# A change to a kernel

A Trainium2 kernel in raw Bass. Each change is traced through the code before it is run; then its result is given, and at the end why.

## The inputs

From the reference program:

~~~python
kernel_name = 'mk_vit_tower_postln_d1_tok_img256_r4_991035'
~~~

The reference program's inputs, by name, type and shape:

~~~text
x: float32 [16, 3, 128, 128]
L0_tok_conv_w: float32 [64, 3, 16, 16]
L0_tok_conv_b: float32 [64]
L0_tok_ln_w: float32 [64]
L0_tok_ln_b: float32 [64]
L0_tok_qkv_w: float32 [192, 64]
L0_tok_qkv_b: float32 [192]
L0_tok_proj_w: float32 [64, 64]
L0_tok_proj_b: float32 [64]
L0_tok_ff_w1: float32 [256, 64]
L0_tok_ff_b1: float32 [256]
L0_tok_ff_w2: float32 [64, 256]
L0_tok_ff_b2: float32 [64]
L0_attn_Wq: float32 [64, 64]
L0_attn_bq: float32 [64]
L0_attn_Wk: float32 [64, 64]
L0_attn_bk: float32 [64]
L0_attn_Wv: float32 [64, 64]
L0_attn_bv: float32 [64]
L0_attn_beta: float32 [2]
L0_ffn_ln1_w: float32 [64]
L0_ffn_ln2_w: float32 [64]
L0_ffn_wq: float32 [64, 64]
L0_ffn_wk: float32 [32, 64]
L0_ffn_wv: float32 [32, 64]
L0_ffn_wo: float32 [64, 64]
L0_ffn_router_w: float32 [8, 64]
L0_ffn_w1: float32 [8, 170, 64]
L0_ffn_w2: float32 [8, 64, 170]
L0_ffn_w3: float32 [8, 170, 64]
~~~

## The kernel

This version passes the check below. Parts that the changes do not touch are left out, as marked.

~~~python
import math
from contextlib import ExitStack
import concourse.bass as bass
from concourse import mybir
ALU = mybir.AluOpType
ACT = mybir.ActivationFunctionType
AX = mybir.AxisListType.X
F32 = mybir.dt.float32
F32R = mybir.dt.float32r
BF16 = mybir.dt.bfloat16
P = 128
B, C, IMG, PATCH = 16, 3, 128, 16
GRID = IMG // PATCH
N = GRID * GRID
D = 64
HALF = 64
COLS = B * N * D // P
HC = COLS // 2
KCH = C * PATCH * PATCH // P
# ... lines 20 to 23 left out
FH, FHD, FKV = 4, 16, 2
NE, HID = 8, 170
REST = HID - P
PER_REST = P // REST
RESTS = -(-NE // PER_REST)
CH = RESTS + NE
UPBUF = 3
def experts_of(chunk):
    if chunk < RESTS:
        return range(chunk * PER_REST, min((chunk + 1) * PER_REST, NE))
    return range(chunk - RESTS, chunk - RESTS + 1)
DOWN_AT = [D * n for n in range(CH + 1)]
EPS = 1e-5
EPS_RMS = 1e-6
XW = 2 * COLS + D
# ... lines 39 to 50 left out
    at = 0
# ... lines 52 to 56 left out
def build(nc, x0, x1, pack_a, pack_b, pack_c, pack_d, pack_e, out):
    with ExitStack() as ctx:
        def sb(name, shape, dt=F32):
            return ctx.enter_context(nc.sbuf_tensor(name, shape, dt))
        made = {}
        def sem(name):
            if name not in made:
                made[name] = ctx.enter_context(nc.semaphore(name))
            return made[name]
        idle_bf = sb("idle_bf", [P, 512], BF16)
        PS = ctx.enter_context(nc.psum_tensor("PS", [P, 8, 512], F32))
# ... lines 68 to 70 left out
        up_w = sb("up_w", [P, 2 * CH * P])
# ... lines 72 to 74 left out
        def a(name):
            return A[:, columns(PACK_A, name)]
        def b(name):
            return Bp[:, columns(PACK_B, name)]
        def c(name):
            return Cp[:, columns(PACK_C, name)]
        shared_x = sb("shared_x", [P, KCH * XW])
        shared_f = sb("shared_f", [P, 4 * COLS])
# ... lines 83 to 85 left out
        kf = sb("kf", [P, COLS])
        emb = kf
        means = sb("means", [P, DOWN_AT[CH] // D])
        squares = sb("squares", [P, COLS])
        normed = sb("normed", [P, COLS])
        sq_sums = sb("sq_sums", [P, 8])
        std = sb("std", [P, 8])
        rstd = sb("rstd", [P, 8])
        std_rms = sb("std_rms", [P, 8])
# ... lines 95 to 98 left out
        pos_b = sb("pos_b", [P, N])
        proj_bias = sb("proj_bias", [P, 1])
        h0 = sb("h0", [P, COLS])
        hidden = shared_f[:, :].rearrange("q (m s c) -> q m s c", m=2, s=2)
        f1 = sb("f1", [P, COLS])
# ... lines 104 to 114 left out
        bias = sb("bias", [P, N])
        q2_bias = sb("q2_bias", [P, 1])
        q2 = qf
        k2 = sb("k2", [P, COLS])
        v2 = sb("v2", [P, W8, D + 1])
        s2 = sb("s2", [P, COLS])
        on = s2[:, :].rearrange("q (w d) -> q w d", d=D)
# ... lines 122 to 139 left out
        h45 = attended
# ... lines 141 to 146 left out
        hh = shared_h[:, 0:CH * 2 * COLS].rearrange("q (c s t) -> q c s t", c=CH, s=2)
# ... lines 148 to 150 left out
        few = {k: sb("r_" + k, [P, 8]) for k in
               ("top", "sum", "first_rank", "second", "second_rank", "total", "total_eps", "rtotal")}
        route_parts = sb("route_parts", [P, 4, 4, 2, 2 * NE])
# ... lines 154 to 163 stand in the diff
            n = CONSTS.index(value)
            return consts[:, n:n + 1]
        def tiles(t):
            return t[:, :].rearrange("q (t d) -> q t d", d=D)
        def half(t, g):
            return t[:, g * HC:(g + 1) * HC]
        def vo_part(h2, p, g):
            return vo[HALF * h2:HALF * h2 + HALF, p, 4 * g:4 * g + 4, :, h2, 0:HD]
        def vo3_part(h2, p, g):
            return vo3[HALF * h2:HALF * h2 + HALF, p, 4 * g:4 * g + 4, :, h2, 0:FHD]
        SCORE_BANKS = (6, 2)
# ... lines 175 to 184 stand in the diff
        PARTS_AT = 5
        ROUTE_AT = 6
# ... lines 187 to 189 left out
        FFN1_BANKS = (6, 1)
        block = ctx.enter_context(nc.Block())
        @block.sync
        def _(sp):
            for n in range(KCH // 2):
                sp.dma_start(x0_sb[:, n, :], x0[n]).then_inc(sem(f"x_loaded0_{n}"), 16)
            sp.dma_start(A[:, :], pack_a).then_inc(sem("pack_a_loaded"), 16)
            for n in range(KCH // 2):
                sp.dma_start(x1_sb[:, n, :], x1[n]).then_inc(sem(f"x_loaded1_{n}"), 16)
            sp.dma_start(Bp[:, :], pack_b).then_inc(sem("pack_b_loaded"), 16)
# ... lines 200 to 205 stand in the diff
                sp.dma_start(rows[0][:, 2 * g:2 * g + 2], tiles(out_sb).rearrange("q (u s) d -> q u s d", s=2)[:, 2 * g:2 * g + 2, 0])\
                    .then_inc(sem("stored"), 16)
            sp.wait_ge(sem("stored"), 64)
        @block.tensor
        def _(pe):
            mm, tp = nc.tensor.matmul, nc.tensor.transpose
            ident = a("ident")
# ... lines 213 to 215 left out
            def conv_products(g, n):
                pe.wait_ge(sem(f"x_loaded{g}_{n}"), 16)
                piece = x1_sb if g else x0_sb
                for k in range(2):
                    for s in range(2):
                        m = mm(PS[HALF * s:HALF * s + HALF, 4 + g, 0:HC], x0_sb[:, n, PAIR + k * D:PAIR + (k + 1) * D],
# ... lines 222 to 228 stand in the diff
                    t = mm(PS[:, CENTRED_BANKS[g], (u % 2) * P:(u % 2 + 1) * P], emb[:, u * P:(u + 1) * P], a("centring"),
                           start=True, stop=True)
# ... lines 231 to 252 left out
            def values(src, w, wide, bank, g):
                for u in (2 * g, 2 * g + 1):
                    at = (u % 2) * 2 * wide
                    t = mm(PS[:, bank, at:at + 2 * wide], src[:, u * P:(u + 1) * P], w, start=True, stop=True)
# ... lines 257 to 263 stand in the diff
                values(f1, b("wv"), D, 4 + g, g).then_inc(sem("v1_mm"), 1)
            def scores1(w):
# ... lines 266 to 285 left out
            def mix1(w):
# ... lines 287 to 291 left out
                for s in range(2):
                    r = slice(HALF * s, HALF * s + HALF)
                    for ch in range(4):
                        at = ((w % 4) * 4 + ch) * wide
# ... lines 296 to 299 left out
            def mixed_to_features(name, bank, g):
                pe.wait_ge(sem(name + "_divided"), g + 1)
                for w in range(4 * g, 4 * g + 4):
                    for s in range(2):
                        r = slice(HALF * s, HALF * s + HALF)
                        t = mm(PS[r, bank, (w % 4) * N:(w % 4 + 1) * N], on[r, w, :], ident[r, r], start=True, stop=True)
                t.then_inc(sem(name + "_back"), 1)
            def project1(g):
# ... lines 308 to 314 stand in the diff
            conv_products(0, 1)
            stay_awake(1, 3)
# ... lines 317 to 325 left out
            mm(PS[:, 2, 0:1], b("proj"), b("bv"), start=True, stop=True).then_inc(sem("proj_bv"), 1)
# ... lines 327 to 329 left out
            ffn_down("ffn1", 0, FFN1_BANKS[0])
            stay_awake(1, 3)
# ... lines 332 to 338 stand in the diff
            ffn_down("ffn1", 1, FFN1_BANKS[1])
            scores1(1)
# ... lines 341 to 362 left out
            def turn2(g):
                pe.wait_ge(sem("att2_shifted"), g + 1)
                for u in (2 * g, 2 * g + 1):
                    t = tp(PS[:, 4 * g + 1, (u % 2) * P:(u % 2 + 1) * P], s2_shift[:, u * P:(u + 1) * P], ident)
                t.then_inc(sem("att2_turned"), 1)
            pe.wait_ge(sem("pack_c_loaded"), 16)
            for g in range(2):
                pe.wait_ge(sem("h3_ready"), g + 1)
# ... lines 371 to 377 stand in the diff
                   start=True, stop=True, skip_group_check=True)
                pe.wait_ge(sem("k2_dve"), g + 1)
# ... lines 380 to 390 left out
            def mix2(g):
                pe.wait_ge(sem("v2_ready"), g + 1)
                pe.wait_ge(sem("att2_probs"), g + 1)
                for u in (2 * g, 2 * g + 1):
                    for s in range(2):
                        for p in range(2):
                            r = slice(HALF * p, HALF * p + HALF)
                            at = ((u % 2) * 2 + s) * (D + 1)
# ... lines 399 to 403 left out
            values(h3, c("av"), D, 2, 0).then_inc(sem("v2_mm"), 1)
            turn2(1)
            values(h3, c("av"), D, 6, 1).then_inc(sem("v2_mm"), 1)
# ... lines 407 to 424 left out
            def scores3(g, hg):
# ... lines 426 to 428 left out
                for w in range(4 * g, 4 * g + 4):
                    for s in range(2):
                        rows = slice(HALF * s + 32 * hg, HALF * s + 32 * hg + 32)
# ... lines 432 to 442 left out
            def mix3(i):
# ... lines 444 to 448 left out
                for w in range(4 * g, 4 * g + 4):
                    for s in range(2):
                        r = slice(HALF * s, HALF * s + HALF)
                        at = ((w % 4) * FKV + ch) * wide
# ... lines 453 to 495 left out
            def router_products():
                pe.wait_ge(sem("router_made"), 3)
                for t8 in range(8):
                    u, s = t8 // 2, t8 % 2
                    t = mm(PS[:, LOGITS_BANK, t8 * 2 * NE:(t8 + 1) * 2 * NE], xf[:, u // 2, s, (u % 2) * P:(u % 2 + 1) * P],
# ... lines 501 to 511 stand in the diff
                pe.wait_ge(sem("xf_ready1"), g + 1)
            pe.wait_ge(sem("up_split"), 2)
            half_ready(0)
            for n in range(2 * CH):
# ... lines 516 to 529 left out
                for v in range(2):
                    at = (2 * ch + v) * P
# ... lines 532 to 534 left out
            def expert_down(e, bank, tok):
                pe.wait_ge(sem("hh_ready"), CH + RESTS + e + 1)
                ch = RESTS + e
                for s in range(2):
                    t = mm(PS[HALF * s:HALF * s + HALF, bank, tok], down_w[:, DOWN_AT[ch]:DOWN_AT[ch] + D], hh[:, ch, s, tok],
                           start=True, stop=True)
                t.then_inc(sem("down_mm"), 1)
            def rests_down(g):
                pe.wait_ge(sem("expert_weighted"), 5 + g)
                tok = slice(g * HC, (g + 1) * HC)
                for ch in range(RESTS):
                    for s in range(2):
                        t = mm(PS[HALF * s:HALF * s + HALF, REST_BANKS[g], tok], down_w[:, DOWN_AT[ch]:DOWN_AT[ch] + D], hh[:, ch, s, tok],
# ... lines 548 to 568 stand in the diff
            spread_rests(0, 0)
            spread_rests(1, 1)
            pe.wait_ge(sem("hh_ready"), 2 * CH - 1)
            spread_routes(0)
            spread_routes(1)
            pe.wait_ge(sem("down_centred"), 1)
            every = slice(0, COLS)
# ... lines 576 to 616 stand in the diff
            def bring_table(func):
                f(table_use[:, :], const(1.0), func)
            def roots(name, dst, factor, eps):
# ... lines 620 to 623 left out
            def gelus(name, u_banks, g, between=None):
                act.wait_ge(sem(name + "_up"), g + 1)
                for m in range(2):
                    if m == 1 and between:
                        between()
# ... lines 629 to 641 stand in the diff
            f(std[:, 0:4], sq_sums[:, 0:4], ACT.Sqrt, scale=1.0 / D, bias=const(EPS)).then_inc(sem("ln0_std"), 1)
            bring_table(ACT.Gelu_apprx_tanh)
# ... lines 644 to 650 stand in the diff
                    t = f(q_groups[:, 4 * g:4 * g + 4, h, :], PS[:, QKV_AT[g][0][0], 0:HC].rearrange("q (w n) -> q w n", n=N), ACT.Identity,
                          scale=b("group_mask")[:, h:h + 1], bias=b("bq")[:, h:h + 1])
# ... lines 653 to 657 left out
            def values1(g):
                act.wait_ge(sem("v1_mm"), g + 1)
                src = PS[HALF:P, 4 + g, 0:HC].rearrange("q (t c e d) -> q t c e d", t=4, c=4, e=2)
# ... lines 661 to 665 left out
            act.wait_ge(sem("vo_set"), 3)
            values1(0)
# ... lines 668 to 674 stand in the diff
                if w >= 2:
                    act.wait_ge(sem("att1_mixed"), w - 1)
# ... lines 677 to 683 left out
            for g in range(2):
                act.wait_ge(sem("att1_back"), g + 1)
# ... lines 686 to 692 stand in the diff
                    .then_inc(sem("q2_act"), 1)
            for g in range(2):
# ... lines 695 to 698 left out
            for g in range(2):
                act.wait_ge(sem("ln1_in"), g + 1)
                f(half(squares, g), half(sum2, g), ACT.Square).then_inc(sem("ln1_squared"), 1)
                at = slice(4 * g, 4 * g + 4)
# ... lines 703 to 717 left out
            def values3(g):
                act.wait_ge(sem("v3_mm"), g + 1)
                for h2_ in range(2):
                    for p in range(2):
                        src = PS[HALF * p:HALF * (p + 1), 3 + 4 * g, 0:P].rearrange(
# ... lines 723 to 757 left out
            for n in range(2 * CH):
# ... lines 759 to 761 left out
                f(gate[:, n % UPBUF, :], PS[:, UP_BANKS[n % UPBUF][0], :], ACT.Silu).then_inc(sem("gated"), 1)
# ... lines 763 to 770 left out
                if n == ROUTE_AT + 3:
                    f(small["silu_minus"][:, :, :], small["shift"][:, :, :], ACT.Silu, bias=const(-1.0))\
                        .then_inc(sem("router_silu"), 1)
# ... lines 774 to 789 stand in the diff
                act.wait_ge(sem("out_normed"), g + 1)
                act.dma_start(rows[1][:, 2 * g:2 * g + 2], tiles(out_sb).rearrange("q (u s) d -> q u s d", s=2)[:, 2 * g:2 * g + 2, 1])\
                    .then_inc(sem("stored"), 16)
# ... lines 793 to 802 stand in the diff
            for h2_ in range(2):
                pool.wait_ge(sem("vo_set"), h2_ + 1)
                g_.memset(vo[HALF * h2_:HALF * h2_ + HALF, :, :, :, h2_, HD:HD + 1], 1.0).then_inc(sem("vo_set"), 1)
            pool.wait_ge(sem("vo_set"), 3)
            g_.memset(vo3[:, :, :, :, :, :], 0.0).then_inc(sem("vo_set"), 1)
            for h2_ in range(2):
                pool.wait_ge(sem("vo_set"), h2_ + 4)
# ... lines 810 to 817 stand in the diff
            g_.tensor_scalar(router_s[:, :], c("router"), a("ln2"), None, ALU.mult).then_inc(sem("router_made"), 1)
            pool.wait_ge(sem("router_made"), 1)
            g_.tensor_copy(router_parts[:, 0], router_s[:, :]).then_inc(sem("router_made"), 1)
            pool.wait_ge(sem("router_made"), 2)
            g_.tensor_tensor(router_parts[:, 1], router_s[:, :], router_parts[:, 0].bitcast(F32),
                             ALU.subtract).then_inc(sem("router_made"), 1)
            g_.tensor_copy(causal_bf[:, :].rearrange("q (t n) -> q t n", t=4),
                           c("causal").unsqueeze(1).to_broadcast([P, 4, 2 * N])).then_inc(sem("masks_made"), 1)
            g_.tensor_copy(ident_bf[:, :], a("ident")).then_inc(sem("masks_made"), 1)
            for g in range(2):
                pool.wait_ge(sem("rope_q"), g + 1)
                g_.tensor_tensor(half(q3, g), half(rope[:, 2], g), half(rope[:, 3], g), ALU.add).then_inc(sem("q3_ready"), 1)
# ... lines 830 to 837 stand in the diff
            g_.tensor_copy(pick[:, :, :].rearrange("k e (s d) -> k e s d", d=D),
                           c("pick").rearrange("k (e s) -> k e s", s=2).unsqueeze(3).to_broadcast([P, NE, 2, D]))\
                .then_inc(sem("masks_made"), 1)
            def pair(dst, x0, x1, op):
# ... lines 842 to 844 left out
            routed, helped = sem("router_step"), sem("router_help")
            pool.wait_ge(routed, 1)
            pair("shift", "logits", spread("top"), ALU.subtract).then_inc(sem("logits_read"), 1)
            pool.wait_ge(routed, 3)
            pair("below1", "rank1", spread("first_rank"), ALU.subtract).then_inc(helped, 1)
            pool.wait_ge(sem("router_silu"), 2)
            pool.wait_ge(routed, 4)
            pair("minus_exp", "silu_minus", small["over_plus"][:, :, :], ALU.mult).then_inc(helped, 1)
            pool.wait_ge(routed, 6)
            pair("more", "others", spread("second"), ALU.subtract).then_inc(helped, 1)
            pool.wait_ge(routed, 8)
            pair("below2", "rank2", spread("second_rank"), ALU.subtract).then_inc(helped, 1)
            pool.wait_ge(helped, 4)
            pair("below", "below1", small["below2"][:, :, :], ALU.mult).then_inc(helped, 1)
            pool.wait_ge(routed, 13)
# ... lines 860 to 877 stand in the diff
                block_sums(name, w, n)
# ... lines 879 to 883 left out
            def invert(name, g, dst, src):
                ts = slice(4 * g, 4 * g + 4)
                ve.wait_ge(sem(name + "_std"), g + 1)
                v.reciprocal(dst[:, ts], src[:, ts]).then_inc(sem(name + "_rstd"), 1)
            def scale(name, g, dst, src, by):
                ts = slice(4 * g, 4 * g + 4)
# ... lines 890 to 892 left out
            def normalised0(g):
                ts = slice(4 * g, 4 * g + 4)
                ve.wait_ge(sem("ln0_rstd"), g + 1)
                v.tensor_tensor(tiles(normed)[:, ts], PS[:, CENTRED_BANKS[g], 0:HC].rearrange("q (t d) -> q t d", d=D),
                                rstd[:, ts].unsqueeze(2).to_broadcast([P, 4, D]), ALU.mult).then_inc(sem("ln0_normed"), 1)
            def place0(g):
                ve.wait_ge(sem("emb_turned"), g + 1)
                v.scalar_tensor_tensor(out=half(h0, g).rearrange("q (w n) -> q w n", n=N),
                                       in0=PS[:, 4 + g, 0:HC].rearrange("q (w n) -> q w n", n=N), scalar=a("ln_w"),
                                       in1=pos_b[:, :].unsqueeze(1).to_broadcast([P, W8 // 2, N]),
                                       op0=ALU.mult, op1=ALU.add).then_inc(sem("ffn1_in"), 1)
            def centre_values2():
                centre("av", c("av"), 2).then_inc(sem("v2_centred"), 1)
                ve.wait_ge(sem("v2_centred"), 1)
                centre("abv", c("abv"), 1).then_inc(sem("v2_centred"), 1)
# ... lines 908 to 917 stand in the diff
                if g == 1:
                    ve.wait_ge(sem("v1_mm"), 2)
                v.tensor_scalar(half(kf, g), PS[:, bank, at:at + HC], b("bk"), None, ALU.add).then_inc(sem("kf_ready"), 1)
# ... lines 921 to 926 left out
            def values1(g):
                ve.wait_ge(sem("v1_mm"), g + 1)
                src = PS[0:HALF, 4 + g, 0:HC].rearrange("q (t c e d) -> q t c e d", t=4, c=4, e=2)
# ... lines 930 to 932 left out
            def shift(name, rows, n):
# ... lines 934 to 937 left out
                v.reduce_max(tops, rows, AX).then_inc(sem(name + "_top"), 1)
# ... lines 939 to 942 left out
            def divide(name, bank, g, heads, size):
# ... lines 944 to 948 left out
                v.tensor_tensor(on[:, 4 * g:4 * g + 4, :].rearrange("q w (h d) -> q w h d", h=heads), mix[:, :, :, 0:size],
# ... lines 950 to 967 stand in the diff
            first_slots1(0, range(3))
# ... lines 969 to 985 left out
                    divide("att1", 4, 0, HEADS, HD)
# ... lines 987 to 993 stand in the diff
                v.scalar_tensor_tensor(out=half(h2, g), in0=PS[:, 2 + g, 0:HC], scalar=proj_bias[:, 0:1],
                                       in1=half(h0, g), op0=ALU.add, op1=ALU.add).then_inc(sem("ffn2_in"), 1)
                up = slice(g * CH * P, (g + 1) * CH * P)
                v.scalar_tensor_tensor(out=up_lo[:, up], in0=up_w[:, up], scalar=a("ln2"), in1=up_hi[:, up].bitcast(F32),
                                       op0=ALU.mult, op1=ALU.subtract).then_inc(sem("up_split"), 1)
# ... lines 999 to 1001 left out
            for g in range(2):
                ve.wait_ge(sem("ffn2_down"), g + 1)
                v.scalar_tensor_tensor(out=half(h3, g), in0=PS[:, 6 + g, 0:HC], scalar=b("ff2_b"),
                                       in1=half(h2, g), op0=ALU.add, op1=ALU.add).then_inc(sem("h3_ready"), 1)
# ... lines 1006 to 1008 left out
            for g in range(2):
                ts = slice(4 * g, 4 * g + 4)
                rows = PS[:, 4 * g, 0:HC].rearrange("q (w n) -> q w n", n=N)
# ... lines 1012 to 1019 left out
                                c("abv").unsqueeze(1).to_broadcast([P, 4, D]), ALU.add).then_inc(sem("v2_ready"), 1)
            less_means("down", down_w[:, :], DOWN_AT[CH] // D).then_inc(sem("down_centred"), 1)
            def divide2(g):
                ts = slice(4 * g, 4 * g + 4)
# ... lines 1024 to 1065 left out
            def normalised(g):
                ts = slice(4 * g, 4 * g + 4)
# ... lines 1068 to 1070 left out
            def low_part(g):
                ts = slice(4 * g, 4 * g + 4)
# ... lines 1073 to 1096 left out
            routes = route_parts[:, :, 2, :]
            routed = sem("router_step")
            helped = sem("router_help")
# ... lines 1100 to 1103 left out
            for n in range(2 * CH):
# ... lines 1105 to 1147 left out
                if n == ROUTE_AT + 9:
                    ve.wait_ge(helped, 5)
                    v.scalar_tensor_tensor(out=small["chosen"][:, :, :], in0=small["below"][:, :, :], scalar=0.0,
                                           in1=small["minus_exp"][:, :, :], op0=ALU.is_equal, op1=ALU.mult).then_inc(routed, 1)
                    ve.wait_ge(routed, 10)
                    sum_of("total", "chosen").then_inc(routed, 1)
                if n == ROUTE_AT + 10:
                    ve.wait_ge(routed, 11)
                    v.scalar_tensor_tensor(out=few["total_eps"][:, :], in0=few["sum"][:, :], scalar=1e-9, in1=few["total"][:, :],
                                           op0=ALU.mult, op1=ALU.add).then_inc(routed, 1)
                    ve.wait_ge(routed, 12)
                    v.reciprocal(few["rtotal"][:, :], few["total_eps"][:, :]).then_inc(routed, 1)
# ... lines 1160 to 1172 stand in the diff
                v.tensor_tensor(hh[0:used, t // 2, t % 2, :], PS[0:used, REST_SPREAD_BANKS[t], :], hh[0:used, t // 2, t % 2, :], ALU.mult)\
# ... lines 1174 to 1210 stand in the diff
        return np.asarray(t[name])
    def both(m):
# ... lines 1213 to 1227 left out
    pos = np.arange(N, dtype=np.float32)[:, None]
# ... lines 1229 to 1233 left out
    pack_a = pack(PACK_A, dict(
        ident=np.eye(P, dtype=np.float32), conv_b=col(w("L0_tok_conv_b")),
# ... lines 1236 to 1276 left out
    down = np.zeros((P, DOWN_AT[CH]), np.float32)
    w2 = w("L0_ffn_w2").transpose(0, 2, 1)
    for ch in range(CH):
        for n, ex in enumerate(experts_of(ch)):
            rows, part = (slice(n * REST, (n + 1) * REST), slice(P, HID)) if ch < RESTS else (slice(0, P), slice(0, P))
# ... lines 1282 to 1301 left out
~~~

## The check

Each version is built for the chip and then run in the instruction-level simulator with its race detector on. The run must end, and the outputs must be finite and agree with the reference within bounds. A version can fail by a data race, a semaphore race, a deadlock, NaN or inf, wrong values, a read of memory that it has not written, or a refusal by the build. The simulator fills memory that was never written with NaN and refuses most reads of bytes that still belong to an earlier tile.

## Change 1, to the kernel above

~~~diff
--- before.py
+++ after.py
@@ -154,10 +154,14 @@
         route_rows = sb("route_rows", [P, COLS], F32R)
         pick = sb("pick", [P, NE, P], F32R)
         pick_rest = sb("pick_rest", [P, 2 * RESTS, PER_REST * REST], F32R)
-        spread_w = up_w[:, 0:4 * COLS].rearrange("q (k c) -> q k c", k=4)
+        route_exact = sb("route_exact", [P, COLS])
+        rest_spread = (shared_f[:, UPBUF * COLS:(UPBUF + 1) * COLS], shared_x[:, (NE + 3) * COLS:(NE + 4) * COLS])
+        def spread_of(e):
+            return up_w[:, e * COLS:(e + 1) * COLS] if e < 5 else shared_x[:, (NE + e - 5) * COLS:(NE + e - 4) * COLS]
         product = shared_x[:, 0:NE * COLS].rearrange("q (e c) -> q e c", e=NE)
         summed = s2
-        total6 = k2
+        total = k2
+        h6 = kf
         out_sb = normed
         CONSTS = (1.0, EPS, EPS_RMS, EPS_RMS * EPS, -1.0)
         def const(value):
@@ -175,10 +179,11 @@
         TURNED_BANKS = ((1, 4), (3, 7))
         UP_BANKS = ((2, 6), (1, 3), (0, 5))
         DOWN_BANKS = (4, 7, 1, 3, 4, 7, 1, 3)
-        REST_SPREAD_BANKS = (1, 3, 2, 6, 2, 6)
+        REST_SPREAD_BANKS = (1, 3, 2, 6)
+        EXACT_AT = 6 * 2 * NE
         LOGITS_BANK = 4
         ROUTED_BANK = 7
-        SPREAD_BANKS = (0, 5, 0, 5, 2, 6, 2, 6)
+        SPREAD_BANKS = (0, 5)
         FINAL_BANKS = (0, 5)
         REST_BANKS = (4, 7)
         HIGH_AFTER = 1
@@ -200,6 +205,22 @@
             sp.dma_start(up_w[:, :], pack_d).then_inc(sem("up_w_loaded"), 16)
             sp.dma_start(Cp[:, :], pack_c).then_inc(sem("pack_c_loaded"), 16)
             sp.dma_start(down_w[:, :], pack_e).then_inc(sem("down_w_loaded"), 16)
+            sp.wait_ge(sem("exact_made"), 1)
+            def send_route(s, e, dst, name):
+                line = EXACT_AT + s * NE + e
+                sp.dma_start(dst, route_exact[line:line + 1, :].unsqueeze(1).to_broadcast([1, dst.shape[0], COLS])).then_inc(sem(name), 16)
+            def send_expert(e):
+                for s in range(2):
+                    send_route(s, e, spread_of(e)[HALF * s:HALF * s + HALF], f"route_sent{min(e, 4 + e // 6 * 2)}")
+            def send_rests(t):
+                for n, e in enumerate(experts_of(t // 2)):
+                    send_route(t % 2, e, rest_spread[t - 4][n * REST:(n + 1) * REST], "rests_sent")
+            send_expert(2)
+            send_expert(3)
+            send_rests(4)
+            send_rests(5)
+            for e in range(4, NE):
+                send_expert(e)
             rows = out.rearrange("(s u p) n d -> s (p n) u d", s=2, p=2)
             for g in range(2):
                 sp.wait_ge(sem("out_normed"), g + 1)
@@ -222,7 +243,7 @@
                                piece[:, n, (2 * k + s) * HC:(2 * k + s + 1) * HC],
                                start=(n == 0 and k == 0), stop=(n == KCH // 2 - 1 and k == 1))
                 if n == KCH // 2 - 1:
-                    m.then_inc(sem(f"conv_summed{g}"), 1)
+                    m.then_inc(sem("conv_summed"), 1)
             def centre_embedding(g):
                 pe.wait_ge(sem(f"emb_ready{g}"), 1)
                 for u in (2 * g, 2 * g + 1):
@@ -257,7 +278,7 @@
                 return t
             def queries_keys1(g):
                 (q_bank, q_at), (k_bank, k_at), _ = QKV_AT[g]
-                pe.wait_ge(sem(f"f1_ready{g}"), 1)
+                pe.wait_ge(sem("f1_ready"), g + 1)
                 mm(PS[:, q_bank, q_at:q_at + HC], b("wq"), half(f1, g), start=True, stop=True).then_inc(sem("q1_mm"), 1)
                 mm(PS[:, k_bank, k_at:k_at + HC], b("wk"), half(f1, g), start=True, stop=True).then_inc(sem("k1_mm"), 1)
             def values1(g):
@@ -308,7 +329,7 @@
                 pe.wait_ge(sem("att1_ready"), g + 1)
                 mm(PS[:, 2 + g, 0:HC], b("proj"), half(attended, g),
                    start=True, stop=True).then_inc(sem("proj_mm"), 1)
-            pe.wait_ge(sem("idle_made"), 1)
+            pe.wait_ge(sem("set_up"), 1)
             stay_awake(7, 3)
             conv_products(0, 0)
             stay_awake(1, 3)
@@ -332,7 +353,7 @@
             queries_keys1(0)
             turn_embedding(1)
             values1(0)
-            pe.wait_ge(sem("proj_bias_made"), 1)
+            pe.wait_ge(sem("biases_made"), 2)
             ffn_up("ffn1", h0, (0, 2), 1)
             pe.wait_ge(sem("vo_set"), 3)
             scores1(0)
@@ -371,7 +392,7 @@
                 cols = slice(g * HC, (g + 1) * HC)
                 mm(PS[:, 4 * g, 0:HC], c("aq"), h3[:, cols], start=True, stop=True).then_inc(sem("q2_mm"), 1)
                 mm(PS[:, 4 * g + 1, 0:HC], c("ak"), h3[:, cols], start=True, stop=True).then_inc(sem("k2_mm"), 1)
-            pe.wait_ge(sem("bias_made"), 2)
+            pe.wait_ge(sem("biases_made"), 4)
             for g in range(2):
                 pe.wait_ge(sem("q2_act"), g + 1)
                 mm(PS[:, 4 * g, 0:HC].rearrange("q (w n) -> q w n", n=N), ident, bias[:, :].unsqueeze(1).to_broadcast([P, 4, N]),
@@ -501,11 +522,9 @@
                            router_parts[:, :, :].rearrange("q l e -> q (l e)"), start=True, stop=True)
                 t.then_inc(sem("logits_mm"), 1)
             def routes_to_rows():
-                pe.wait_ge(sem("route_split"), 1)
+                pe.wait_ge(sem("route_split"), 2)
                 for u in range(4):
-                    t = mm(PS[:, ROUTED_BANK, u * P:(u + 1) * P],
-                           route_parts[:, u].rearrange("q c l k -> q (c l k)"), ident,
-                           start=True, stop=True)
+                    t = tp(PS[:, ROUTED_BANK, u * P:(u + 1) * P], route_parts[:, u].rearrange("q c l k -> q (c l k)"), ident)
                 t.then_inc(sem("routes_turned"), 1)
             def half_ready(g):
                 pe.wait_ge(sem("xf_ready0"), g + 1)
@@ -548,21 +567,18 @@
                                start=(ch == 0), stop=(ch == RESTS - 1))
                 t.then_inc(sem("rest_mm"), 1)
             def spread_routes(e):
-                rows = slice(4 * NE * (e % 4), 4 * NE * (e % 4 + 1))
+                rows = slice(4 * NE * (e % 3), 4 * NE * (e % 3 + 1))
                 mm(PS[:, SPREAD_BANKS[e], :], pick[rows, e, :], route_rows[rows, :], start=True, stop=True)\
                     .then_inc(sem("routes_spread"), 1)
             def spread_rests(t, group):
                 rows = slice(4 * NE * group, 4 * NE * (group + 1))
                 mm(PS[0:PER_REST * REST, REST_SPREAD_BANKS[t], :], pick_rest[rows, t, :], route_rows[rows, :], start=True, stop=True)\
                     .then_inc(sem("rests_spread"), 1)
-            def open_final(g):
-                pe.wait_ge(sem("h45_centred"), g + 1)
-                mm(PS[:, FINAL_BANKS[g], 0:HC], ident, half(h45, g), start=True, stop=True, skip_group_check=True)
-            def turn_into_final(src, g):
+            def turn_total(g):
+                pe.wait_ge(sem("total_ready"), g + 1)
                 for u in (2 * g, 2 * g + 1):
-                    t = mm(PS[:, FINAL_BANKS[g], (u % 2) * P:(u % 2 + 1) * P], src[:, u * P:(u + 1) * P], ident,
-                           start=False, stop=True, skip_group_check=True)
-                return t
+                    t = tp(PS[:, FINAL_BANKS[g], (u % 2) * P:(u % 2 + 1) * P], total[:, u * P:(u + 1) * P], ident)
+                t.then_inc(sem("total_turned"), 1)
             pe.wait_ge(sem("route_rows_made"), 1)
             pe.wait_ge(sem("masks_made"), 3)
             pe.wait_ge(sem("hh_ready"), 2 * CH - 2)
@@ -576,41 +592,22 @@
             expert_down(0, DOWN_BANKS[0], every)
             pe.wait_ge(sem("hh_ready"), 2 * CH)
             spread_rests(2, 2)
-            spread_rests(3, 3)
+            spread_rests(3, 0)
+            pe.wait_ge(sem("exact_made"), 1)
             expert_down(1, DOWN_BANKS[1], every)
             pe.wait_ge(sem("rest_weighted"), 1)
             expert_down(2, DOWN_BANKS[2], every)
-            pe.wait_ge(sem("routes_out"), 2)
-            spread_routes(2)
-            spread_routes(3)
+            pe.wait_ge(sem("rest_weighted"), 2)
+            expert_down(3, DOWN_BANKS[3], every)
+            for e in range(4, NE):
+                pe.wait_ge(sem("expert_weighted"), e - 3)
+                expert_down(e, DOWN_BANKS[e], every)
             pe.wait_ge(sem("rest_weighted"), 4)
-            spread_rests(4, 0)
-            spread_rests(5, 1)
-            expert_down(3, DOWN_BANKS[3], every)
-            pe.wait_ge(sem("expert_weighted"), 1)
-            expert_down(4, DOWN_BANKS[4], every)
-            pe.wait_ge(sem("rest_weighted"), 6)
-            spread_routes(4)
-            spread_routes(5)
-            pe.wait_ge(sem("expert_weighted"), 2)
-            expert_down(5, DOWN_BANKS[5], every)
-            pe.wait_ge(sem("routes_out"), 4)
-            open_final(0)
-            open_final(1)
-            pe.wait_ge(sem("routes_out"), 6)
-            spread_routes(6)
-            spread_routes(7)
-            pe.wait_ge(sem("expert_weighted"), 3)
-            expert_down(6, DOWN_BANKS[6], every)
+            pe.wait_ge(sem("last_rests"), 2)
             rests_down(0)
             rests_down(1)
-            pe.wait_ge(sem("expert_weighted"), 4)
-            expert_down(7, DOWN_BANKS[7], every)
-            for g in range(2):
-                pe.wait_ge(sem("total6_ready"), g + 1)
-                turn_into_final(total6, g)
-                pe.wait_ge(sem("last_weighted"), g + 1)
-                turn_into_final(product[:, NE - 1], g).then_inc(sem("h6_ready"), 1)
+            turn_total(0)
+            turn_total(1)
         @block.scalar
         def _(act):
             f = nc.scalar.activation
@@ -629,13 +626,13 @@
                     f(hidden[:, m, :, g * HC:(g + 1) * HC],
                       PS[:, u_banks[g]:u_banks[g] + 2, m * HC:(m + 1) * HC],
                       ACT.Gelu_apprx_tanh, bias=b("ff1_b")[:, m:m + 1]).then_inc(sem(name + "_gelu"), 1)
-            act.wait_ge(sem("consts_made"), 1)
+            act.wait_ge(sem("set_up"), 2)
             bring_table(ACT.Sqrt)
             def squares0(g):
                 act.wait_ge(sem("emb_centred"), g + 1)
                 f(half(squares, g), PS[:, CENTRED_BANKS[g], 0:HC], ACT.Square).then_inc(sem("ln0_squared"), 1)
             act.wait_ge(sem("pack_a_loaded"), 16)
-            act.wait_ge(sem("conv_summed0"), 1)
+            act.wait_ge(sem("conv_summed"), 1)
             f(half(emb, 0), PS[:, 4, 0:HC], ACT.Identity, bias=a("conv_b")).then_inc(sem("emb_ready0"), 1)
             squares0(0)
             act.wait_ge(sem("ln0_sq_sum"), 1)
@@ -644,7 +641,7 @@
             act.wait_ge(sem("pack_b_loaded"), 16)
             gelus("ffn1", (0, 2), 0, lambda: squares0(1))
             act.wait_ge(sem("ffn1_down"), 1)
-            f(half(f1, 0), PS[:, FFN1_BANKS[0], 0:HC], ACT.Identity, bias=b("ff2_b")).then_inc(sem("f1_ready0"), 1)
+            f(half(f1, 0), PS[:, FFN1_BANKS[0], 0:HC], ACT.Identity, bias=b("ff2_b")).then_inc(sem("f1_ready"), 1)
             def queries1(g):
                 act.wait_ge(sem("q1_mm"), g + 1)
                 for h in range(2):
@@ -668,7 +665,7 @@
             gelus("ffn1", (0, 2), 1)
             bring_table(ACT.Exp)
             act.wait_ge(sem("ffn1_down"), 2)
-            f(half(f1, 1), PS[:, FFN1_BANKS[1], 0:HC], ACT.Identity, bias=b("ff2_b")).then_inc(sem("f1_ready1"), 1)
+            f(half(f1, 1), PS[:, FFN1_BANKS[1], 0:HC], ACT.Identity, bias=b("ff2_b")).then_inc(sem("f1_ready"), 1)
             scale1 = float(HD) ** -0.5
             for w in range(W8):
                 act.wait_ge(sem("att1_turned"), w + 1)
@@ -686,7 +683,7 @@
                 f(half(attended, g), PS[:, g, 0:HC], ACT.Copy).then_inc(sem("att1_ready"), 1)
             for g in range(2):
                 gelus("ffn2", (4, 0), g)
-            act.wait_ge(sem("bias_made"), 2)
+            act.wait_ge(sem("biases_made"), 4)
             for g in range(2):
                 act.wait_ge(sem("q2_mm"), g + 1)
                 f(half(q2, g), PS[:, 4 * g, 0:HC], ACT.Identity, scale=float(D) ** -0.5, bias=q2_bias[:, :])\
@@ -774,16 +771,15 @@
                 if n == ROUTE_TURN - 1:
                     act.wait_ge(sem("routes_turned"), 1)
                     f(route_rows[:, :], PS[:, ROUTED_BANK, :], ACT.Copy).then_inc(sem("route_rows_made"), 1)
-            for e in range(NE):
+            f(route_exact[EXACT_AT:EXACT_AT + 2 * NE, :], PS[EXACT_AT:EXACT_AT + 2 * NE, ROUTED_BANK, :], ACT.Copy).then_inc(sem("exact_made"), 1)
+            for e in range(2):
                 act.wait_ge(sem("routes_spread"), e + 1)
-                if e >= 4:
-                    act.wait_ge(sem("expert_weighted"), e - 3)
-                f(spread_w[:, e % 4, :], PS[:, SPREAD_BANKS[e], :], ACT.Copy).then_inc(sem("routes_out"), 1)
+                f(spread_of(e), PS[:, SPREAD_BANKS[e], :], ACT.Copy).then_inc(sem("routes_out"), 1)
             for g in range(2):
                 if g == 0:
                     bring_table(ACT.Sqrt)
                 act.wait_ge(sem("h6_ready"), g + 1)
-                f(half(squares, g), PS[:, FINAL_BANKS[g], 0:HC], ACT.Square).then_inc(sem("lnf_squared"), 1)
+                f(half(squares, g), half(h6, g), ACT.Square).then_inc(sem("lnf_squared"), 1)
             roots("lnf", std, 1.0 / D, EPS)
             rows = out.rearrange("(s u p) n d -> s (p n) u d", s=2, p=2)
             for g in range(2):
@@ -793,10 +789,10 @@
         @block.gpsimd
         def _(pool):
             g_ = nc.gpsimd
-            g_.memset(idle_bf[:, :], 0.0).then_inc(sem("idle_made"), 1)
+            g_.memset(idle_bf[:, :], 0.0).then_inc(sem("set_up"), 1)
             for n, value in enumerate(CONSTS):
                 t = g_.memset(consts[:, n:n + 1], value)
-            t.then_inc(sem("consts_made"), 1)
+            t.then_inc(sem("set_up"), 1)
             g_.memset(minus_half[:, :], -0.5)
             g_.memset(v2[:, :, D:D + 1], 1.0)
             g_.memset(vo[:, :, :, :, :, :], 0.0).then_inc(sem("vo_set"), 1)
@@ -810,8 +806,8 @@
                 g_.memset(vo3[HALF * h2_:HALF * h2_ + HALF, :, :, :, h2_, FHD:FHD + 1], 1.0).then_inc(sem("vo_set"), 1)
             pool.wait_ge(sem("vo_set"), 6)
             pool.wait_ge(sem("ln0_sq_sum"), 2)
-            g_.tensor_scalar(std[:, 4:8], sq_sums[:, 4:8], 1.0 / D, EPS, ALU.mult, ALU.add).then_inc(sem("ln0_above"), 1)
-            pool.wait_ge(sem("ln0_above"), 1)
+            g_.tensor_scalar(std[:, 4:8], sq_sums[:, 4:8], 1.0 / D, EPS, ALU.mult, ALU.add).then_inc(sem("variance"), 1)
+            pool.wait_ge(sem("variance"), 1)
             g_.tensor_tensor(rstd[:, 4:8], std[:, 4:8], minus_half[:, 4:8], ALU.pow).then_inc(sem("ln0_rstd"), 1)
             pool.wait_ge(sem("pack_a_loaded"), 16)
             pool.wait_ge(sem("pack_c_loaded"), 16)
@@ -830,8 +826,8 @@
             for g in range(2):
                 at = slice(4 * g, 4 * g + 4)
                 pool.wait_ge(sem("rms2_sq_sum"), g + 1)
-                g_.tensor_scalar(std_rms[:, at], sq_sums[:, at], EPS_RMS, None, ALU.add).then_inc(sem("rms2_above"), 1)
-                pool.wait_ge(sem("rms2_above"), g + 1)
+                g_.tensor_scalar(std_rms[:, at], sq_sums[:, at], EPS_RMS, None, ALU.add).then_inc(sem("variance"), 1)
+                pool.wait_ge(sem("variance"), 2 + g)
                 g_.tensor_tensor(rstd_rms[:, at], std_rms[:, at], minus_half[:, at], ALU.pow).then_inc(sem("rms2_rstd"), 1)
             g_.tensor_copy(pick_rest[:, :, :].rearrange("k t (n j) -> k (t n) j", n=PER_REST),
                            c("pick_rest").unsqueeze(2).to_broadcast([P, 2 * RESTS * PER_REST, REST]))
@@ -860,18 +856,35 @@
             pair("weights", "chosen", spread("rtotal"), ALU.mult).then_inc(helped, 1)
             routes = small["weights"][:, :, :].rearrange("q (u s) e -> q u (s e)", s=2)
             pool.wait_ge(helped, 6)
-            four = routes.unsqueeze(2).to_broadcast([P, 4, 4, 2 * NE])
-            g_.tensor_copy(route_parts[:, :, :, 0, :].bitcast(F32R), four).then_inc(helped, 1)
+            three = routes.unsqueeze(2).to_broadcast([P, 4, 3, 2 * NE])
+            g_.tensor_copy(route_parts[:, :, 0:3, 0, :].bitcast(F32R), three).then_inc(helped, 1)
+            g_.tensor_copy(route_parts[:, :, 3, :, :], routes.unsqueeze(2).to_broadcast([P, 4, 2, 2 * NE])).then_inc(sem("route_split"), 1)
             pool.wait_ge(helped, 7)
-            g_.tensor_tensor(route_parts[:, :, :, 1, :], four, route_parts[:, :, :, 0, :], ALU.subtract).then_inc(sem("route_split"), 1)
+            g_.tensor_tensor(route_parts[:, :, 0:3, 1, :], three, route_parts[:, :, 0:3, 0, :], ALU.subtract).then_inc(sem("route_split"), 1)
+            for t in (4, 5):
+                used = REST * len(experts_of(t // 2))
+                pool.wait_ge(sem("rests_sent"), 16 * len(experts_of(t // 2)))
+                g_.tensor_tensor(hh[0:used, t // 2, t % 2, :], hh[0:used, t // 2, t % 2, :], rest_spread[t - 4][0:used], ALU.mult)\
+                    .then_inc(sem("last_rests"), 1)
+            def sum_pair(dst, other):
+                g_.tensor_tensor(product[:, dst], product[:, dst], product[:, other], ALU.add).then_inc(sem("pairs_summed"), 1)
+            pool.wait_ge(sem("expert_weighted"), 2)
+            sum_pair(0, 1)
+            pool.wait_ge(sem("expert_weighted"), 4)
+            sum_pair(2, 3)
+            pool.wait_ge(sem("pairs_summed"), 2)
+            sum_pair(0, 2)
+            pool.wait_ge(sem("pairs_summed"), 3)
+            pool.wait_ge(sem("experts_summed"), 1)
+            sum_pair(0, 4)
         @block.vector
         def _(ve):
             v = nc.vector
             def block_sums(name, w, n):
-                v.reduce_sum(means[:, 0:n], w.rearrange("q (n d) -> q n d", d=D), AX).then_inc(sem(name + "_sum"), 1)
+                v.reduce_sum(means[:, 0:n], w.rearrange("q (n d) -> q n d", d=D), AX).then_inc(sem("block_sums"), 1)
             def less_means(name, w, n):
                 blocks = w.rearrange("q (n d) -> q n d", d=D)
-                ve.wait_ge(sem(name + "_sum"), 1)
+                ve.wait_ge(sem("block_sums"), 1 + ("av", "abv", "down").index(name))
                 return v.scalar_tensor_tensor(out=blocks, in0=means[:, 0:n].unsqueeze(2).to_broadcast([P, n, D]),
                                               scalar=-1.0 / D, in1=blocks, op0=ALU.mult, op1=ALU.add)
             def centre(name, w, n):
@@ -908,10 +921,10 @@
             def make_bias():
                 v.tensor_scalar(q2_bias[:, :], c("abq"), float(D) ** -0.5, None, ALU.mult)
                 v.tensor_scalar(bias[:, :], c("cosines")[:, N:2 * N], c("beta")[:, 1:2], None, ALU.mult)\
-                    .then_inc(sem("bias_made"), 1)
-                ve.wait_ge(sem("bias_made"), 1)
+                    .then_inc(sem("biases_made"), 1)
+                ve.wait_ge(sem("biases_made"), 3)
                 v.scalar_tensor_tensor(out=bias[:, :], in0=c("cosines")[:, 0:N], scalar=c("beta")[:, 0:1], in1=bias[:, :],
-                                       op0=ALU.mult, op1=ALU.add).then_inc(sem("bias_made"), 1)
+                                       op0=ALU.mult, op1=ALU.add).then_inc(sem("biases_made"), 1)
             def keys1(g):
                 ve.wait_ge(sem("k1_mm"), g + 1)
                 bank, at = QKV_AT[g][1]
@@ -950,18 +963,18 @@
                                 rec.unsqueeze(3).to_broadcast([P, 4, heads, size]), ALU.mult)\
                     .then_inc(sem(name + "_divided"), 1)
             ve.wait_ge(sem("pack_a_loaded"), 16)
-            v.tensor_scalar(pos_b[:, :], a("pos"), a("ln_b"), None, ALU.add).then_inc(sem("pos_b_made"), 1)
+            v.tensor_scalar(pos_b[:, :], a("pos"), a("ln_b"), None, ALU.add).then_inc(sem("biases_made"), 1)
             sum_squares("ln0", 0)
             invert("ln0", 0, rstd, std)
             normalised0(0)
-            ve.wait_ge(sem("pos_b_made"), 1)
+            ve.wait_ge(sem("biases_made"), 1)
             place0(0)
-            ve.wait_ge(sem("conv_summed1"), 1)
+            ve.wait_ge(sem("conv_summed"), 2)
             v.tensor_scalar(half(emb, 1), PS[:, 5, 0:HC], a("conv_b"), None, ALU.add).then_inc(sem("emb_ready1"), 1)
             sum_squares("ln0", 1)
             ve.wait_ge(sem("pack_b_loaded"), 16)
             ve.wait_ge(sem("proj_bv"), 1)
-            v.tensor_tensor(proj_bias[:, :], PS[:, 2, 0:1], b("bp"), ALU.add).then_inc(sem("proj_bias_made"), 1)
+            v.tensor_tensor(proj_bias[:, :], PS[:, 2, 0:1], b("bp"), ALU.add).then_inc(sem("biases_made"), 1)
             normalised0(1)
             keys1(0)
             place0(1)
@@ -987,7 +1000,7 @@
             ve.wait_ge(sem("up_w_loaded"), 16)
             v.tensor_scalar(up_hi[:, :], up_w[:, :], a("ln2"), None, ALU.mult).then_inc(sem("up_high"), 1)
             divide("att1", 5, 1, HEADS, HD)
-            ve.wait_ge(sem("proj_bias_made"), 1)
+            ve.wait_ge(sem("biases_made"), 2)
             ve.wait_ge(sem("up_high"), 1)
             for g in range(2):
                 ve.wait_ge(sem("proj_mm"), g + 1)
@@ -1160,13 +1173,13 @@
                 if n in (ROUTE_AT + 11, ROUTE_AT + 12):
                     g = n - ROUTE_AT - 11
                     ts = slice(4 * g, 4 * g + 4)
-                    v.reduce_sum(means[:, ts], tiles(h45)[:, ts], AX).then_inc(sem("h45_sum"), 1)
+                    v.reduce_sum(means[:, ts], tiles(h45)[:, ts], AX).then_inc(sem("h45_step"), 1)
                 if n in (ROUTE_AT + 13, ROUTE_AT + 14):
                     g = n - ROUTE_AT - 13
                     ts = slice(4 * g, 4 * g + 4)
-                    ve.wait_ge(sem("h45_sum"), g + 1)
+                    ve.wait_ge(sem("h45_step"), g + 1)
                     v.scalar_tensor_tensor(out=tiles(h45)[:, ts], in0=means[:, ts].unsqueeze(2).to_broadcast([P, 4, D]),
-                                           scalar=-1.0 / D, in1=tiles(h45)[:, ts], op0=ALU.mult, op1=ALU.add).then_inc(sem("h45_centred"), 1)
+                                           scalar=-1.0 / D, in1=tiles(h45)[:, ts], op0=ALU.mult, op1=ALU.add).then_inc(sem("h45_step"), 1)
             def weight_rest(t):
                 used = REST * len(experts_of(t // 2))
                 ve.wait_ge(sem("rests_spread"), t + 1)
@@ -1174,37 +1187,42 @@
                     .then_inc(sem("rest_weighted"), 1)
             for t in range(4):
                 weight_rest(t)
-            for e in range(NE - 1):
+            for e in range(NE):
                 ve.wait_ge(sem("down_mm"), e + 1)
-                ve.wait_ge(sem("routes_out"), e + 1)
-                v.tensor_tensor(product[:, e], PS[:, DOWN_BANKS[e], :], spread_w[:, e % 4], ALU.mult)\
+                if e < 2:
+                    ve.wait_ge(sem("routes_out"), e + 1)
+                else:
+                    ve.wait_ge(sem(f"route_sent{min(e, 4 + e // 6 * 2)}"), 32 if e < 4 else 64)
+                v.tensor_tensor(product[:, e], PS[:, DOWN_BANKS[e], :], spread_of(e), ALU.mult)\
                     .then_inc(sem("expert_weighted"), 1)
-                if e:
-                    ve.wait_ge(sem("expert_weighted"), e + 1)
-                    if e > 1:
-                        ve.wait_ge(sem("experts_summed"), e - 1)
-                    v.tensor_tensor(summed[:, :], product[:, 0] if e == 1 else summed[:, :], product[:, e], ALU.add)\
-                        .then_inc(sem("experts_summed"), 1)
-                if e == 1:
-                    weight_rest(4)
-                    weight_rest(5)
-            ve.wait_ge(sem("experts_summed"), NE - 2)
-            for g in range(2):
+                if e == 5:
+                    ve.wait_ge(sem("expert_weighted"), 6)
+                    v.tensor_tensor(product[:, 4], product[:, 4], product[:, 5], ALU.add).then_inc(sem("experts_summed"), 1)
+            ve.wait_ge(sem("expert_weighted"), NE)
+            v.tensor_tensor(summed[:, :], product[:, 6], product[:, 7], ALU.add).then_inc(sem("experts_summed"), 1)
+            ve.wait_ge(sem("experts_summed"), 2)
+            ve.wait_ge(sem("pairs_summed"), 4)
+            v.tensor_tensor(summed[:, :], summed[:, :], product[:, 0], ALU.add).then_inc(sem("experts_summed"), 1)
+            ve.wait_ge(sem("experts_summed"), 3)
+            def total_of(g):
                 ve.wait_ge(sem("rest_mm"), g + 1)
-                v.tensor_tensor(half(total6, g), half(PS[:, REST_BANKS[g], :], g), half(summed, g), ALU.add)\
-                    .then_inc(sem("total6_ready"), 1)
-            ve.wait_ge(sem("down_mm"), NE)
-            ve.wait_ge(sem("routes_out"), NE)
-            for g in range(2):
-                v.tensor_tensor(half(product[:, NE - 1], g), half(PS[:, DOWN_BANKS[NE - 1], :], g), half(spread_w[:, (NE - 1) % 4], g), ALU.mult)\
-                    .then_inc(sem("last_weighted"), 1)
+                v.tensor_tensor(half(total, g), half(PS[:, REST_BANKS[g], :], g), half(summed, g), ALU.add)\
+                    .then_inc(sem("total_ready"), 1)
+            def residual_of(g):
+                ve.wait_ge(sem("total_turned"), g + 1)
+                ve.wait_ge(sem("h45_step"), g + 3)
+                v.tensor_tensor(half(h6, g), PS[:, FINAL_BANKS[g], 0:HC], half(h45, g), ALU.add).then_inc(sem("h6_ready"), 1)
+            total_of(0)
+            total_of(1)
+            residual_of(0)
+            residual_of(1)
             for g in range(2):
                 sum_squares("lnf", g)
             for g in range(2):
                 invert("lnf", g, rstd, std)
                 ts = slice(4 * g, 4 * g + 4)
                 ve.wait_ge(sem("lnf_rstd"), g + 1)
-                v.tensor_tensor(tiles(out_sb)[:, ts], PS[:, FINAL_BANKS[g], 0:HC].rearrange("q (t d) -> q t d", d=D),
+                v.tensor_tensor(tiles(out_sb)[:, ts], tiles(h6)[:, ts],
                                 rstd[:, ts].unsqueeze(2).to_broadcast([P, 4, D]), ALU.mult).then_inc(sem("out_normed"), 1)
 def layouts(np, t):
     def w(name):
~~~

### Trace

1. The hunks, in order.
 - Buffers: adds `route_exact` ([P, 512] fp32), `rest_spread` (slot 3 of `shared_f`, slot 11 of `shared_x`) and `spread_of(e)` (`up_w` slots 0..4, `shared_x` slots 8..10). `total` is `k2`, `h6` is `kf`.
 - Banks: `REST_SPREAD_BANKS` (1, 3, 2, 6), `SPREAD_BANKS` (0, 5), `EXACT_AT` = 96.
 - SP: waits `exact_made`, then sends broadcast DMAs on `route_sent2/3/4/6` and `rests_sent`.
 - Merged semaphores: `conv_summed`, `f1_ready`, `set_up`, `biases_made`, `variance`, `block_sums`, `h45_step`.
 - PE: `tp` in `routes_to_rows`, a wait of 2 on `route_split`, group changes, a new expert loop, `turn_total`.
 - ACT: the exact copy from bank 7, two spread copies, squares of `h6`.
 - Pool: split copies of the routes, multiplies for the last rests, four pair sums.
 - DVE: eight expert products, two sums, total, residual and norm.

2. Constants. COLS = 16*64*64/128 = 512, REST = 42, PER_REST = 3, RESTS = 3, CH = 11. `up_w` has 2816 columns and five slots need 2560. `shared_x` has 6*(1024+64) = 6528 and slot 11 ends at 6144. `shared_f` has 2048 and slot 3 is exactly 1536..2048. All slices are in bounds. Any other alias of the `shared_x` tail stands in lines left out.

3. Merged engine semaphores. `conv_summed` is incremented by PE alone, g=0 then g=1, with waits of 1 and 2. `f1_ready` is ACT alone, with waits g+1. `set_up` is Pool alone: the idle memset gives 1 and the constants give 2. Each Q7 core works through its share in instruction order, and completion needs all eight cores, so the second completion follows the first. `variance` counts 1, 2, 3 on Pool, against waits 1 and 2+g. `biases_made` is DVE alone: pos 1, proj 2, then 3 and 4 in `make_bias`; waits are 1, 2, 3, 4. The call of `make_bias` is left out. `h45_step` counts 1, 2 (sums) at n = 17, 18 and 3, 4 at n = 19, 20, inside 22 trips; waits g+1 and g+3 match. `block_sums` waits 1, 2, 3 for av, abv, down; the down sum is in a left-out line.

4. Route split. Column index in `route_parts` is c*32 + l*16 + k. The copy to `route_parts[:, :, 3, :, :]` covers 96..127, shape [P,4,2,16]; c = 0..2 keep high and low. Both `route_split` increments come from Pool, and PE waits 2. `tp` on fp32 writes fp32 to four disjoint parts of bank 7, and nothing accumulates. Row 96 + s*8 + e is what `line` addresses, so the exact value goes to the right half.

5. Does anything overwrite bank 7 before the exact copy? The up banks are 0,1,2,3,5,6, and rest spreads use 1,3,2,6. The first writer is `expert_down(1, DOWN_BANKS[1], every)`, preceded by `pe.wait_ge(sem("exact_made"), 1)`. That line closes the question. The ACT access starts at partition 96 with 16 partitions.

6. Group changes. `spread_rests(3, 0)` reads rows 0..31 of `pick_rest` column t=3. The contents of that constant are left out; earlier t=4 used group 0. Banks 2 and 6 differ for t=2 and t=3, so these two row tiles do not share a bank.

7. DMA form. The source is one partition, then step 0 count 64 (or 42), then 512. The partition comes from dim 0 only and the repeat stays inside that row, which a source may do. The destination is [64, 512] against [1, 64, 512], with equal element counts; whether the builder objects to the rank is something the Trainium skill does not say.

8. Expert semaphores. `min(e, 4 + e // 6 * 2)` gives 2, 3, 4, 4, 6, 6 for e = 2..7. `route_sent2` and `route_sent3` each get two DMAs = 32, and the wait is 32. `route_sent4` and `route_sent6` each get four = 64, and the wait is 64 for both experts. Every wait is for the full total, so no mixture can meet it early.

9. Rest semaphore. `send_rests(4)` runs over `experts_of(2)` = range(6, 8), two DMAs on `"rests_sent"` into `rest_spread[0]`. `send_rests(5)` issues two more on the same name into `rest_spread[1]`. The total is 64, with no wait on SP between them. Pool runs `pool.wait_ge(sem("rests_sent"), 16 * len(experts_of(t // 2)))`: 32 for t=4 and again 32 for t=5. Does anything make 32 mean "the first two landed"? The DMA page of the Trainium skill ("DMA: Bandwidth & Descriptors") says completion is not FIFO per issuing engine, and that with DMAs in flight on one semaphore a later one's early engine increments can fill the count. A 42-partition transfer uses k = 14 engines, so 2 comes at once from the sequencer for each DMA; the four DMAs give 8 before any data.

10. So the t=4 wait can be met by a mixture of increments from four DMAs. The t=5 wait adds nothing at all: even under FIFO completion it passes while the t=5 transfers are in flight, and Pool then reads `rest_spread[1][0:used]` unordered with their writes. No other Pool wait in between covers them.

11. Remaining waits. `expert_down` for e=4..7 waits 1..4 on `expert_weighted` for banks 4, 7, 1, 3, which are freed by experts 0..3. Experts 2 and 3 wait `rest_weighted` 1 and 2 for banks 1 and 3. `rests_down` waits 5+g, covering banks 4 and 7. Pool's pair sums give `pairs_summed` 1..4, and the DVE waits 4. `experts_summed` runs 1, 2, 3. No cycle appears: Pool's `last_rests` needs only DMAs and hidden values, and PE reaches it after its loop.

12. Final banks. `turn_total` overwrites banks 0 and 5 after `total_ready`, which follows DVE's `routes_out` waits, so ACT has read them. `h6` in `kf` is written after `total_turned` and `h45_step` 3, 4. This part is ordered.

13. Weighing. The one fault found is the partial wait on `rests_sent`, present on every schedule. It shows two faces: an ambiguous wait of 32 out of 64 fed by four unordered DMAs, and the unordered read that follows for t=5. The wait comes before the read, so a semaphore race is forecast first, with the data race behind it as the nearest alternative.

Verdict before the run: it fails with a semaphore race (chance of passing: 4 in 100).

### Result

The version failed with a semaphore race.

~~~text
SemaphoreRace: Pool (I-1105) waits for semaphore $114 rests_sent >= 32, which can be met by SP (I-68) (incremented it to 16), SP (I-69) (incremented it to 32) and also by SP (I-70) (incremented it to 48), SP (I-71) (incremented it to 64): on hardware the wait may pass after either.
~~~

## Trying a fix

Steps 9 and 10 found it: Pool (I-1105) waits for 32, while SP (I-68) and SP (I-69) for t=4 and SP (I-70) and SP (I-71) for t=5 all raise `rests_sent`, up to 64. Only that total proves both buffers landed, and waiting for it needs no further semaphore.

~~~diff
--- before.py
+++ after.py
@@ -864,5 +864,5 @@
             for t in (4, 5):
                 used = REST * len(experts_of(t // 2))
-                pool.wait_ge(sem("rests_sent"), 16 * len(experts_of(t // 2)))
+                pool.wait_ge(sem("rests_sent"), 32 * len(experts_of(t // 2)))
                 g_.tensor_tensor(hh[0:used, t // 2, t % 2, :], hh[0:used, t // 2, t % 2, :], rest_spread[t - 4][0:used], ALU.mult)\
                     .then_inc(sem("last_rests"), 1)
~~~

`experts_of(2)` has two members, so both Pool waits now ask for 64, the full count of the four DMAs, and no mixture can meet it early. SP issues all four without waiting for Pool, so no cycle arises. The shared waits of 64 on `route_sent4` and `route_sent6` already count every DMA. The remaining risk is a second fault in the expert tail or in buffer aliases left out. Chance of passing: 85 in 100.

The patched version passed the check.

The run confirms that both Pool waits at the full total satisfy the check and that no cycle or later fault shows there; the patched version was not run on a chip. The patch cures the fault. It gives up one overlap: the t = 4 multiply now also waits for the t = 5 transfers, which a semaphore per buffer would avoid. The forecast is right that `route_sent4` and `route_sent6` already wait for their totals.

## Why change 1 failed

While several DMAs can be in flight on one semaphore, a wait on it for less than the sum of all their increments does not say that any given one has landed. The rule rests on the DMA page of the Trainium skill: completion is not FIFO per issuing engine.

Before the change, PE spread these two rests into banks, and DVE waited `rests_spread` at t + 1 for each. A chip would be exposed too: Pool could multiply `hh` by bytes that have not landed (not run).

The trace in hindsight. The forecast of a semaphore race was right. Steps 9 and 10 decided it, and both hold. Step 1 is wrong in one count: it gives the DVE two sums, but the diff has three that raise `experts_summed`, as the count 1, 2, 3 in step 11 reflects; the verdict does not rest on it. The data race named as the nearest alternative has the same root, and the patched version shows neither. Steps 2, 3 and 6 rested partly on left-out lines. Step 7 left the rank of the DMA operands open; the patched version, with the same line, settles that the build accepts it.

To carry over. Where several DMAs in flight share a semaphore, add up the increments of every call that uses the name, save those ordered after the wait or after the increments that the wait counts; a wait below that total identifies none of them, and a repeated wait for the same value protects nothing new.
